# A change to a kernel

A Trainium2 kernel in raw Bass. Each change is traced through the code before it is run; then its result is given, and at the end why.

## The inputs

From the reference program:

~~~python
kernel_name = 'mk_seq_preln_d1_jaxref_r8_8492e7'
~~~

The reference program's inputs, by name, type and shape:

~~~text
L0_attn_x: float32 [2, 1024, 128]
L0_attn_h_filter: float32 [4, 128]
L0_attn_g_filter: float32 [4, 128]
L0_attn_h_synth: float32 [4, 128]
L0_attn_g_synth: float32 [4, 128]
L0_attn_norm_gamma: float32 [128]
L0_attn_norm_beta: float32 [128]
L0_ffn_gate_w: float32 [16, 128]
L0_ffn_up_w: float32 [16, 512, 128]
L0_ffn_up_b: float32 [16, 512]
L0_ffn_gw: float32 [16, 512, 128]
L0_ffn_gb: float32 [16, 512]
L0_ffn_down_w: float32 [16, 128, 512]
L0_ffn_down_b: float32 [16, 128]
L0_ffn_sh_gate_w: float32 [256, 128]
L0_ffn_sh_up_w: float32 [256, 128]
L0_ffn_sh_down_w: float32 [128, 256]
~~~

## The kernel

This version passes the check below. Parts that the changes do not touch are left out, as marked.

~~~python
from contextlib import ExitStack
import concourse.bass as bass
from concourse import mybir
ALU = mybir.AluOpType
ACT = mybir.ActivationFunctionType
AX = mybir.AxisListType
F32 = mybir.dt.float32
F16 = mybir.dt.float16
BF16 = mybir.dt.bfloat16
I32 = mybir.dt.int32
U32 = mybir.dt.uint32
P = 128
LN_EPS = 1e-5
ATTN_EPS = 1e-6
HEAD = 8
def wavelet_attention_moe(nc, x, packed, weights, shared, down_b, out):
    NB, SEQ, C = x.shape
    TOK = NB * SEQ
    E, _, KINDS, FT, _ = weights.shape
    SHT = shared.shape[1] // KINDS
    CAP = -(-TOK * 2 // E)
    BLK = TOK // 256
    BPB = BLK // NB
    NT = TOK // P
    N1, N2 = SEQ // 2, SEQ // 4
    ROW = C + E
    GBUF = 6
    CH = CAP // P
    BITS = 30
    HI = 16
    h_rows = nc.dram_tensor("h_rows", [TOK, ROW], F32)
    ctx = ExitStack()
    with ctx:
        ctx.enter_context(nc.allow_low_precision(reason="exact integers"))
        def sb(name, shape, dt=F32):
            return ctx.enter_context(nc.sbuf_tensor(name, shape, dt))
        def sem(name):
            return ctx.enter_context(nc.semaphore(name))
        bank = [ctx.enter_context(nc.psum_tensor(f"bank{i}", [P, 512], F32)) for i in range(8)]
        ident = sb("ident", [P, P])
        same8 = sb("same8", [P, P])
        same8_bf = sb("same8_bf", [P, P], BF16)
# ... lines 43 to 58 left out
        sh_wT = sb("sh_wT", [P, 6, P])
        x_tok = sb("x_tok", [P, NT, C])
        x1 = sb("x1", [P, NT, C])
# ... lines 62 to 65 left out
        at = [0]
        def carve(n, base=None):
            if base is not None:
                at[0] = base
            a = area[:, at[0]:at[0] + n]
            at[0] += n
            return a
# ... lines 73 to 79 left out
        one_hi = carve(2048, 0).bitcast(F16).rearrange("p (n a e) -> p n a e", a=HI, e=8)
        one_lo = carve(2048).bitcast(F16).rearrange("p (n b e) -> p n b e", b=HI, e=8)
        sel = carve(5 * 256).rearrange("p (k n) -> p k n", k=5)
        sh_hid = carve(2 * 512).rearrange("p (t n) -> p t n", t=2)
        slot_i = carve(3 * 256).bitcast(I32).rearrange("p (k n) -> p k n", k=3)
        slot_h = carve(256).bitcast(F16).rearrange("p (k n) -> p k n", k=2)
        ext = carve(256)
        score2 = carve(256)
# ... lines 88 to 93 left out
        l2f, expf, qf, vT = (flat_hT[:, 512 * k:512 * k + 512] for k in range(4))
        kT = flat_hrow[:, 0:512]
        down_b_bc = x_tok
        junk = sb("junk", [P, 256], BF16)
        sgate = sb("sgate", [P, 2, 512])
        SGB = 1024 // CAP
        sgate_e = sgate[:, :, :].rearrange("p t n -> p (t n)").rearrange("p (s n) -> p s n", n=CAP)
        UP_BANKS = [bank[i] for i in (0, 1, 2, 6, 7)]
        def up_bank(q):
            return UP_BANKS[q % len(UP_BANKS)]
# ... lines 104 to 107 left out
        shift = sb("shift", [P, NT])
        zsum = sb("zsum", [P, 2])
        cnt = sb("cnt", [P, 4], BF16)
        ibits = sb("ibits", [P, 4], I32)
        itab = sb("itab", [P, 32])
        itabT = sb("itabT", [HI, 256])
        rows = sb("rows", [P, 2, CH, 8], U32)
# ... lines 115 to 147 left out
        s_hnv = sem("s_hnv")
        s_hna = sem("s_hna")
# ... lines 150 to 168 left out
        s_cnt = sem("s_cnt")
        s_tot = sem("s_tot")
        s_shg = sem("s_shg")
        s_shu = sem("s_shu")
        s_shsil = sem("s_shsil")
        s_shhid = sem("s_shhid")
        s_shout = sem("s_shout")
        s_base = sem("s_base")
# ... lines 177 to 196 left out
        s_dve = sem("s_dve")
# ... lines 198 to 202 left out
        PHASE = ((1, 0), (0, 1), (1, 1), (0, 2))
        TAPS = (((0, 0), (1, 1), (2, 2)), ((3, 1), (4, 2)))
        def tap_sum(f, k):
            return (taps[:, 8 + 4 * f:9 + 4 * f], comb[:, f, 2:3], taps[:, 11 + 4 * f:12 + 4 * f],
                    comb[:, f, 0:1], comb[:, f, 1:2])[k]
        NORMS = [("x", 0), ("x", 1), ("t", 0), ("t", 1), ("x1", 0), ("t", 2), ("x1", 1), ("t", 3), ("x1", 2), ("x1", 3)]
        def norm_no(kind, g):
            return NORMS.index((kind, g)) + 1
        def norm_tiles_of(n):
            kind, g = NORMS[n - 1]
            return tiles(g) if kind == "x" else group(g)
        LAST = NT // 4 - 1
        def group(g):
            return slice(4 * g, 4 * g + 4)
        def psum_t(i):
            return bank[i // 4][:, (i % 4) * P:(i % 4 + 1) * P]
        def tiles(b):
            return slice(b * NT // NB, (b + 1) * NT // NB)
        PERIOD = 8
        def fill(it, plan):
            some = False
            for at_step, do in plan.items():
                n, off = divmod(it - at_step, PERIOD)
                if off == 0 and 0 <= n < LAST:
                    do(n)
                    some = True
            return some
        block = ctx.enter_context(nc.Block())
        @block.sync
        def _(sp):
            def load_x(b):
                sp.dma_start(x_tok[:, tiles(b), :].rearrange("p (k r) c -> p k (r c)", r=2),
                             x_v[:, b * BPB:(b + 1) * BPB, :]).then_inc(s_x[b], 16)
            load_x(0)
            sp.dma_start(consts[:, :], packed).then_inc(s_const, 16)
            load_x(1)
            sp.dma_start(sh_wT[:, :, :], shared).then_inc(s_shw, 16)
            for e in range(E):
                sp.dma_start(wT[:, e, :, :, :], weights[e]).then_inc(s_wT[e], 16)
            for b in range(NB):
                sp.wait_ge(s_hna, 2 * (b + 1))
                if b == NB - 1:
                    sp.wait_ge(s_hnv, 1)
                sp.wait_ge(s_hrow, 1)
                sp.dma_start(h_v[:, b * BPB:(b + 1) * BPB, :],
                             hrow[:, tiles(b), :].rearrange("p (k r) c -> p k (r c)", r=2)).then_inc(s_hstore, 16)
            sp.dma_start(down_b_bc[:, :, :].rearrange("p e c -> p (e c)"),
                         down_b.rearrange("e c -> (e c)").partition_broadcast(P)).then_inc(s_db_in, 16)
            for n in range(NT // 4):
                sp.wait_ge(s_base, n + 1)
                sp.dma_start(out_v[:, 2 * n:2 * n + 2, :],
                             x1[:, 4 * n:4 * n + 4, :].rearrange("p (k r) c -> p k (r c)", r=2)).then_inc(s_store, 16)
            sp.wait_ge(s_hstore, 16 * NB)
            sp.wait_ge(s_store, 16 * (NT // 4))
            sp.wait_ge(s_scat, 16 * CH * E)
        @block.gpsimd
        def _(pool):
            step = [0]
            def link(ins):
                step[0] += 1
                ins.then_inc(s_pool, 1)
                pool.wait_ge(s_pool, step[0])
# ... lines 265 to 289 left out
            pool.iota(token_no[:, :], pattern=[[1, 2], [256, BLK], [0, E]], base=0, channel_multiplier=2,
                      allow_small_or_imprecise_dtypes=True).then_inc(s_masks, 1)
            def norm_scale(n):
                w = norm_tiles_of(n)
                pool.wait_ge(s_stats, n)
                pool.tensor_tensor(rstd[:, w], var_eps[:, w], half_pow[:, w], ALU.pow).then_inc(s_rstd, 1)
# ... lines 296 to 300 left out
            for k, (r, o) in enumerate(PHASE):
                dst = part if k else acc
                link(pool.tensor_tensor(dst, xp[:, r, 1, o:o + N1], taps[:, 4 + k:5 + k].to_broadcast([P, N1]), ALU.mult))
                if k:
                    ins = pool.tensor_tensor(acc, acc, part, ALU.add)
                    if k < 3:
                        link(ins)
            ins.then_inc(s_h1p, 1)
            pool.wait_ge(s_xnv, NB)
            pool.wait_ge(s_xna, NB)
            pool.tensor_tensor(x_tok[:, :, :], x_tok[:, :, :],
                               beta_bc.unsqueeze(1).to_broadcast([P, NT, C]), ALU.add).then_inc(s_xb, 1)
            for n in range(3, len(NORMS) + 1):
                norm_scale(n)
            def gather(e):
                g, k = divmod(e, 8)
                if e % 8 == 0:
                    pool.wait_ge(s_rows, g + 1)
                if e >= GBUF:
                    pool.wait_ge(s_eo, CH * (e - GBUF + 1))
                for c in range(CH):
                    pool.indirect_dma_start(out=gath[:, e % GBUF, c, :], out_offset=None, in_=h_rows[:, :],
                                            in_offset=bass.IndirectOffsetOnAxis(ap=rows[:, g, c, k:k + 1], axis=0),
                                            ).then_inc(s_gath[e % GBUF], 16)
            def scatter(e):
                g, k = divmod(e, 8)
                if e == 0:
                    pool.wait_ge(s_store, 16 * (NT // 4))
                else:
                    pool.wait_ge(s_scat, 16 * CH * e)
                for c in range(CH):
                    pool.wait_ge(s_eo, CH * e + c + 1)
                    pool.indirect_dma_start(out=out_rows, in_=eo[:, e % 2, c, :], in_offset=None,
                                            out_offset=bass.IndirectOffsetOnAxis(ap=rows[:, g, c, k:k + 1], axis=0),
                                            compute_op=ALU.add).then_inc(s_scat, 16)
            pool.wait_ge(s_hstore, 16 * NB)
            for e in range(GBUF - 1):
                gather(e)
            for e in range(E):
                if e + GBUF - 1 < E:
                    gather(e + GBUF - 1)
                scatter(e)
        def weigh(act, e):
            act.wait_ge(s_eb, e + 1)
            for c in range(CH):
                act.activation(eo[:, e % 2, c, :], eo[:, e % 2, c, :], ACT.Copy,
                               scale=gath[:, e % GBUF, c, C + e:C + e + 1]).then_inc(s_eo, 1)
        @block.scalar
        def _(act):
            def diagonals(first, scales):
                for k, scale in enumerate(scales):
                    last = act.activation(diag[:, first + k, :], ident[:, :], ACT.Copy, scale=scale)
                last.then_inc(s_diag, 1)
            def norm_tiles(those, dst, src):
                for i in those:
                    last = act.activation(dst(i), src(i), ACT.Identity, bias=shift[:, i:i + 1],
                                          scale=rstd[:, i:i + 1])
                return last
            def norm_x(b):
                act.wait_ge(s_shift, b + 1)
                norm_tiles(range(8 * b + 1, 8 * b + 8, 2), lambda i: xn_tok[:, i, :],
                           lambda i: x_tok[:, i, :]).then_inc(s_xna, 1)
            def keep_xp(b, r):
                act.wait_ge(s_xnT, 2 * b + r + 1)
                act.copy(xp[:, r, b, 1:N1 + 1], bank[2 * b + r][:, :]).then_inc(s_xp, 1)
            act.wait_ge(s_ident, 1)
            act.wait_ge(s_const, 16)
# ... lines 368 to 384 left out
            act.wait_ge(s_qvT, 2)
            act.copy(kT[:, :], bank[7][:, :]).then_inc(s_kT, 1)
            act.wait_ge(s_attnT, 2)
            act.copy(ap_[:, 1, 1:N2 + 1], bank[7][:, 0:N2]).then_inc(s_apa, 1)
            for b in range(NB):
                act.wait_ge(s_up2, b + 1)
                act.copy(r1p[:, b, 2:N1 + 2:2], bank[5 + b][:, 0:N2]).then_inc(s_r1a, 1)
            def normalise_sum(g):
                act.wait_ge(s_shift, norm_no("t", g))
                norm_tiles(range(4 * g, 4 * g + 4), lambda i: x1[:, i, :], psum_t).then_inc(s_aff, 1)
            def features(g):
                act.wait_ge(s_shift, norm_no("x1", g))
                norm_tiles(range(4 * g, 4 * g + (2 if g == LAST else 4)), lambda i: hrow[:, i, 0:C],
                           lambda i: x1[:, i, :]).then_inc(s_hna, 1)
            def keep_hT(g):
                act.wait_ge(s_hTp, g + 1)
                act.copy(hT[:, group(g), :].rearrange("p i t -> p (i t)"), bank[6 + g % 2][:, :]).then_inc(s_hT, 1)
            normalise_sum(0)
            normalise_sum(1)
# ... lines 404 to 412 left out
            act.wait_ge(s_score, 1)
            act.copy(hrow[:, :, C:ROW].rearrange("p (k r) e -> p k r e", r=2),
                     sel[:, 0, :].rearrange("p (r e k) -> p k r e", r=2, e=E)).then_inc(s_hrow, 1)
            for n in range(4):
                for t in range(SHT):
                    act.wait_ge(s_shg, SHT * n + t + 1)
                    if n:
                        act.wait_ge(s_shhid, 4 * n)
                    act.activation(sgate[:, t, :], bank[t][:, :], ACT.Silu).then_inc(s_shsil, 1)
            for q in range(E * FT):
                e, j = divmod(q, FT)
                act.wait_ge(s_gu, q + 1)
                if q >= SGB:
# ... lines 426 to 432 left out
        def _(dve):
            step = [0]
            def link(ins):
                step[0] += 1
                ins.then_inc(s_dve, 1)
                dve.wait_ge(s_dve, step[0])
            def row_stats(n, src):
                w = norm_tiles_of(n)
                for i in range(w.start, w.stop):
                    last = dve.bn_stats(stats[:, i, :], src(i))
                link(last)
                for i in range(w.start, w.stop):
                    last = dve.bn_aggr(mean_var[:, i, :], stats[:, i, :])
                link(last)
                dve.tensor_scalar(var_eps[:, w], mean_var[:, w, 1], LN_EPS, None, ALU.add).then_inc(s_stats, 1)
            def norm_shift(n):
                w = norm_tiles_of(n)
                dve.wait_ge(s_rstd, n)
                dve.scalar_tensor_tensor(shift[:, w], mean_var[:, w, 0], -1.0, rstd[:, w], ALU.mult, ALU.mult).then_inc(s_shift, 1)
            def norm_tiles(those, dst, src):
                for i in those:
                    last = dve.tensor_scalar(dst(i), src(i), rstd[:, i:i + 1], shift[:, i:i + 1], ALU.mult, ALU.add)
                return last
# ... lines 456 to 484 left out
            def level2(dst, t0):
                link(dve.tensor_scalar(dst, l1p[:, :, 0:N1:2], taps[:, t0:t0 + 1], None, ALU.mult))
                for k in range(1, 4):
                    ins = dve.scalar_tensor_tensor(dst, l1p[:, :, k:k + N1:2], taps[:, t0 + k:t0 + k + 1], dst,
                                                   ALU.mult, ALU.add)
                    if k < 3:
                        link(ins)
                return ins
# ... lines 493 to 528 left out
            def x1_t(i):
                return x1[:, i, :]
            def stats_of_sum(g):
                dve.wait_ge(s_up1, g + 1)
                row_stats(norm_no("t", g), psum_t)
            def block_out(g):
                dve.wait_ge(s_aff, g + 1)
                link(dve.tensor_tensor(x1[:, group(g), :], x1[:, group(g), :],
                                       gamma_bc.unsqueeze(1).to_broadcast([P, 4, C]), ALU.mult))
                if g == 0:
                    dve.wait_ge(s_xb, 1)
                dve.tensor_tensor(x1[:, group(g), :], x1[:, group(g), :], x_tok[:, group(g), :], ALU.add).then_inc(s_x1b, 1)
            def stats_of_x1(g):
                dve.wait_ge(s_x1b, g + 1)
                row_stats(norm_no("x1", g), x1_t)
# ... lines 544 to 554 left out
            norm_shift(norm_no("x1", LAST))
            dve.wait_ge(s_shift, len(NORMS))
            norm_tiles(range(4 * LAST + 2, 4 * LAST + 4), lambda i: hrow[:, i, 0:C], x1_t).then_inc(s_hnv, 1)
            dve.wait_ge(s_scT, 1)
            link(dve.tensor_copy(score2[:, :].rearrange("p (t r) -> p r t", r=2),
                                 bank[5][:, 0:256].rearrange("p (r t) -> p r t", r=2)))
            thr, cand, inc = ibits[:, 0:1], ibits[:, 1:2], ibits[:, 2:3]
            dve.memset(thr, 0)
            link(dve.memset(cand, 1 << (BITS - 1)))
            def shared_hid(n, half, t):
                w = slice(256 * half, 256 * half + 256)
                dve.wait_ge(s_shsil, SHT * n + t + 1)
                dve.wait_ge(s_shu, SHT * n + t + 1)
                if n:
                    dve.wait_ge(s_shout, n)
                dve.tensor_tensor(sh_hid[:, t, w], bank[2 + t][:, w], sgate[:, t, w], ALU.mult).then_inc(s_shhid, 1)
            def shared_add(n, half):
                dve.wait_ge(s_shout, n + 1)
                x1_w = x1[:, 4 * n + 2 * half:4 * n + 2 * half + 2, :].rearrange("p i c -> p (i c)")
                ins = dve.tensor_tensor(x1_w, bank[4][:, 256 * half:256 * half + 256], x1_w, ALU.add)
                if half:
                    ins.then_inc(s_base, 1)
            for it in range(BITS):
                bit = BITS - 1 - it
                dve.tensor_scalar(junk[:, :], score2[:, :], cand.bitcast(F32), 0.0, ALU.is_ge, ALU.add,
                                  accum_out=cnt[:, 0:1]).then_inc(s_cnt, 1)
                fill(it, {2: lambda n: shared_hid(n, 0, 0), 4: lambda n: shared_hid(n, 0, 1),
                          5: lambda n: shared_hid(n, 1, 0), 6: lambda n: shared_hid(n, 1, 1),
                          10: lambda n: shared_add(n, 0), 11: lambda n: shared_add(n, 1)})
                dve.wait_ge(s_tot, it + 1)
                link(dve.tensor_scalar(inc, bank[5][:, 511:512], float(CAP), float(1 << bit), ALU.is_ge, ALU.mult))
                if bit:
                    link(dve.scalar_tensor_tensor(cand, inc, 1 << (bit - 1), thr, ALU.bitwise_or, ALU.bitwise_or))
                step[0] += 1
                dve.tensor_tensor(thr, thr, inc, ALU.bitwise_or).then_inc(s_dve, 1)
            dve.wait_ge(s_dve, step[0])
            gt, eq, scan_gt, scan_eq, slot_eq = (sel[:, k, :] for k in range(5))
            slot_gt = score2[:, :]
            thr_f = thr.bitcast(F32)
            dve.tensor_scalar(gt, score2[:, :], thr_f, 0.0, ALU.is_gt, ALU.add, accum_out=cnt[:, 1:2])
            dve.tensor_scalar(eq, score2[:, :], thr_f, 0.0, ALU.is_equal, ALU.add,
                              accum_out=cnt[:, 2:3]).then_inc(s_cnt, 1)
            dve.wait_ge(s_cnt, BITS + 1)
            dve.tensor_tensor_scan(scan_gt, gt, gt, 0.0, ALU.add, ALU.max)
            link(dve.tensor_tensor_scan(scan_eq, eq, eq, 0.0, ALU.add, ALU.max))
            dve.wait_ge(s_tot, BITS + 1)
            dve.scalar_tensor_tensor(slot_gt, scan_gt, bank[5][:, 510:511], gt, ALU.add, ALU.mult)
            dve.scalar_tensor_tensor(slot_eq, scan_eq, bank[5][:, 511:512], eq, ALU.add, ALU.mult).then_inc(s_pos, 1)
            dve.wait_ge(s_posT, 1)
            link(dve.tensor_scalar(slot_i[:, 0, :].rearrange("p (r k e) -> p r k e", r=2, k=BLK),
# ... lines 605 to 609 left out
            def one_hot(dst, k, g):
                part = slot_h[:, k, :].rearrange("p (n e) -> p n e", e=8)[:, g::2, :]
                for a in range(HI):
                    last = dve.tensor_scalar(dst[:, g::2, a, :], part, float(a), None, ALU.is_equal)
                return last
            def times_token(g):
                lo = one_lo[:, g::2, :, :]
                tok_g = token_no[:, :].rearrange("p (n e) -> p n e", e=8)[:, g::2, :]
                return dve.tensor_tensor(lo, lo, tok_g.unsqueeze(2).to_broadcast([P, NT, HI, 8]), ALU.mult)
            def own_expert(g):
                dve.wait_ge(s_tab, g + 1)
                link(dve.tensor_tensor(ext[:, 0:P].rearrange("p (b e) -> p b e", e=8),
                                       bank[6 + g][:, 0:P].rearrange("p (b e) -> p b e", e=8),
                                       pick[:, :].unsqueeze(1).to_broadcast([P, HI, 8]), ALU.mult))
                dve.tensor_reduce(itab[:, g * HI:(g + 1) * HI], ext[:, 0:P].rearrange("p (b e) -> p b e", e=8), AX.X,
                                  ALU.add).then_inc(s_itab, 1)
            def keep_table(g):
                dve.wait_ge(s_itT, g + 1)
                dve.tensor_copy(itabT[:, g * P:(g + 1) * P], bank[5][0:HI, 0:P]).then_inc(s_itTe, 1)
            def slot_rows(g):
                dve.wait_ge(s_spread, g + 1)
                link(dve.tensor_tensor(ext[:, P:2 * P].rearrange("p (g e a) -> p g e a", g=CH, e=8),
                                       bank[5][:, P:2 * P].rearrange("p (g a e) -> p g e a", g=CH, e=8),
                                       pick[:, :].unsqueeze(1).unsqueeze(1).to_broadcast([P, CH, 8, 8]), ALU.mult))
                dve.tensor_reduce(rows[:, g, :, :].rearrange("p c e -> p (c e)"),
                                  ext[:, P:2 * P].rearrange("p (m a) -> p m a", a=8), AX.X, ALU.add).then_inc(s_rows, 1)
            link(one_hot(one_lo, 1, 0))
            times_token(0)
# ... lines 638 to 642 left out
            one_hot(one_hi, 0, 1).then_inc(s_hot, 1)
            slot_rows(0)
            own_expert(1)
            shared_hid(LAST, 0, 0)
            keep_table(1)
            shared_hid(LAST, 0, 1)
            slot_rows(1)
            shared_hid(LAST, 1, 0)
            shared_hid(LAST, 1, 1)
            def keep_x(e):
                dve.wait_ge(s_xsT, e + 1)
                if e >= 2:
                    dve.wait_ge(s_gu, FT * (e - 1))
                dve.tensor_copy(xselT[:, e % 2, :], bank[5][:, 0:CAP]).then_inc(s_xs, 1)
            def add_bias(e):
                dve.wait_ge(s_dn, e + 1)
                if e >= 2:
                    dve.wait_ge(s_scat, 16 * CH * (e - 1))
                dve.tensor_tensor(eo[:, e % 2, :, :], bank[3 + e % 2][:, 0:CAP].rearrange("p (c d) -> p c d", c=CH),
                                  down_b_bc[:, e, :].unsqueeze(1).to_broadcast([P, CH, C]), ALU.add).then_inc(s_eb, 1)
            dve.wait_ge(s_db_in, 16)
            keep_x(0)
            shared_add(LAST, 0)
            shared_add(LAST, 1)
            for q in range(E * FT):
                e, j = divmod(q, FT)
                dve.wait_ge(s_sil, q + 1)
                if e >= 2:
                    dve.wait_ge(s_dn, e - 1)
                dve.scalar_tensor_tensor(hidden[:, e % 2, j, :], up_bank(q)[:, 0:CAP], biasT[:, 0, j, e:e + 1],
                                         sgate_e[:, q % SGB, :], ALU.add, ALU.mult).then_inc(s_hid, 1)
                if j == 1 and e > 0:
                    add_bias(e - 1)
# ... lines 676 to 679 left out
        def _(pe):
            pe.wait_ge(s_ident, 1)
            def stay_warm(n, spare):
                for _ in range(n):
                    pe.matmul(spare[:, 0:P], ident[:, :], ident[:, :], start=True, stop=True)
# ... lines 685 to 697 left out
            def place(n, t):
                blk, par = divmod(4 * n + t, 2)
                return blk // BPB, par, (blk % BPB) * P, bank[n][:, t * P:(t + 1) * P]
            def add_xn(n):
                pe.wait_ge(s_xp, 2 * (n // 2) + 2)
                for t in range(4):
                    b, par, m0, dst = place(n, t)
                    pe.matmul(dst, xp[:, par, b, m0 + 1:m0 + 1 + P], ident[:, :], start=(t == 0), stop=False,
                              skip_group_check=True)
            def synth(n, those, band, d0):
                for t in those:
                    b, par, m0, dst = place(n, t)
                    for k, o in TAPS[par]:
                        last = pe.matmul(dst, band[:, b, m0 + o:m0 + o + P], diag[:, d0 + k, :], start=False,
                                         stop=(d0 == 4 and o == 2), skip_group_check=True)
                return last
            def synth2_high(n, those=range(4)):
                if n // 2 == 0:
                    pe.wait_ge(s_h1a, 1)
                else:
                    pe.wait_ge(s_h1p, 1)
                pe.wait_ge(s_diag, 2)
                synth(n, those, h1p, 9)
            def synth2_low(n):
                pe.wait_ge(s_diag, 3)
                pe.wait_ge(s_r1v, n // 2 + 1)
                pe.wait_ge(s_r1a, n // 2 + 1)
                synth(n, range(4), r1p, 4).then_inc(s_up1, 1)
# ... lines 726 to 763 left out
            def synth1_odd(b, band, d0):
                for k, o in TAPS[1]:
                    last = pe.matmul(bank[5 + b][:, 0:N2], diag[:, d0 + k, :], band[:, b, o:o + N2],
                                     start=(d0 == 9 and k == 3), stop=(d0 == 4 and o == 2), skip_group_check=True)
                return last
# ... lines 769 to 781 left out
            def features_T(n):
                pe.wait_ge(s_hna, n + 1)
                if n == LAST:
                    pe.wait_ge(s_hnv, 1)
                if n >= 2:
                    pe.wait_ge(s_hT, n - 1)
                for t in range(4):
                    last = pe.transpose(bank[6 + n % 2][:, t * P:(t + 1) * P], hrow[:, 4 * n + t, 0:C], ident[:, :])
                last.then_inc(s_hTp, 1)
            def router(n):
                pe.wait_ge(s_hT, n + 1)
                for i in range(4 * n, 4 * n + 4):
                    blk, par = divmod(i, 2)
                    o = par * P + blk
                    last = pe.matmul(bank[4][:, o:par * P + P:BLK], hT[:, i, :], gate_wT, start=True, stop=True)
                return last
            WARM_T = (8, 8, 2, 4)
            WARM_I, WARM_E, WARM_S, WARM_L, WARM_C = 0, 0, 3, 3, 3
# ... lines 800 to 810 left out
                last = pe.transpose(bank[5][:, r * P:(r + 1) * P], sel[:, 0, r * P:(r + 1) * P], ident[:, :])
            last.then_inc(s_scT, 1)
            pe.wait_ge(s_masks, 1)
            def count(n, *pairs):
                pe.wait_ge(s_cnt, n)
                for k, (mask, col) in enumerate(pairs):
                    last = pe.matmul(bank[5][:, 511:512], mask[:, :], cnt[:, col:col + 1], start=(k == 0),
                                     stop=(k == len(pairs) - 1))
                last.then_inc(s_tot, 1)
            def shared_up(n, t, kind):
                if n:
                    pe.wait_ge(s_shhid, 4 * n)
                rhs = hT[:, 4 * n:4 * n + 4, :].rearrange("p i t -> p (i t)")
                pe.matmul(bank[2 * kind + t][:, :], sh_wT[:, 2 * kind + t, :], rhs, start=True,
                          stop=True).then_inc((s_shg, s_shu)[kind], 1)
            def shared_down(n, t):
                pe.wait_ge(s_shhid, 4 * n + 2 * (t // 2) + 2)
                if n:
                    pe.wait_ge(s_base, n)
                for k in range(SHT):
                    last = pe.matmul(bank[4][:, t * P:(t + 1) * P], sh_hid[:, k, t * P:(t + 1) * P], sh_wT[:, 4 + k, :],
                                     start=(k == 0), stop=(k == SHT - 1))
                if t == 3:
                    last.then_inc(s_shout, 1)
            stay_warm(WARM_C, bank[6])
            pe.wait_ge(s_shw, 16)
            pe.wait_ge(s_scT, 1)
            for it in range(BITS):
                count(it + 1, (same8_bf, 0))
                if not fill(it, {0: lambda n: shared_up(n, 0, 0), 1: lambda n: shared_up(n, 0, 1),
                                 2: lambda n: shared_up(n, 1, 0), 3: lambda n: shared_up(n, 1, 1),
                                 6: lambda n: shared_down(n, 0), 7: lambda n: shared_down(n, 1),
                                 8: lambda n: shared_down(n, 2), 9: lambda n: shared_down(n, 3)}):
                    stay_warm(WARM_S, bank[6])
            pe.wait_ge(s_cnt, BITS + 1)
            pe.matmul(bank[5][:, 510:511], earlier[:, :], cnt[:, 1:2], start=True, stop=True)
            pe.matmul(bank[5][:, 511:512], same8_bf[:, :], cnt[:, 1:2], start=True, stop=False)
            pe.matmul(bank[5][:, 511:512], earlier[:, :], cnt[:, 2:3], start=False, stop=True).then_inc(s_tot, 1)
            pe.wait_ge(s_pos, 1)
            for r in range(2):
                pe.matmul(bank[5][:, r * P:(r + 1) * P], score2[:, r:256:2], ident[:, :], start=True, stop=False)
                last = pe.matmul(bank[5][:, r * P:(r + 1) * P], sel[:, 4, r:256:2], ident[:, :], start=False, stop=True)
            last.then_inc(s_posT, 1)
            for t in range(SHT):
                shared_up(LAST, t, 0)
                shared_up(LAST, t, 1)
            stay_warm(WARM_I, bank[4])
            def table(g):
                pe.wait_ge(s_hot, g + 1)
                for i in range(NT):
                    n = 2 * i + g
                    last = pe.matmul(bank[6 + g][:, 0:P], one_hi[:, n, :, :].rearrange("p a e -> p (a e)"),
                                     one_lo[:, n, :, :].rearrange("p b e -> p (b e)"), start=(i == 0), stop=(i == NT - 1))
                last.then_inc(s_tab, 1)
            def turn_table(g):
                pe.wait_ge(s_itab, g + 1)
                pe.transpose(bank[5][0:HI, 0:P], itab[:, g * HI:(g + 1) * HI], ident[:, :]).then_inc(s_itT, 1)
            def spread(g):
                pe.wait_ge(s_itTe, g + 1)
                pe.matmul(bank[5][:, P:2 * P], sel_lo[:, :], itabT[:, g * P:(g + 1) * P], start=True,
                          stop=True).then_inc(s_spread, 1)
            table(0)
            turn_table(0)
            spread(0)
            table(1)
            pe.wait_ge(s_rows, 1)
            turn_table(1)
            spread(1)
            def turn_x(e):
                pe.wait_ge(s_gath[e % GBUF], 16 * CH * (e // GBUF + 1))
                if e == 0:
                    pe.wait_ge(s_rows, 2)
                else:
                    pe.wait_ge(s_xs, e)
                for c in range(CH):
                    last = pe.transpose(bank[5][:, c * P:(c + 1) * P], gath[:, e % GBUF, c, 0:C], ident[:, :])
                last.then_inc(s_xsT, 1)
            LAG = 3
            def down(q):
                e, j = divmod(q, FT)
                pe.wait_ge(s_hid, q + 1)
                if q == FT:
                    pe.wait_ge(s_base, NT // 4)
                if j == 0 and e >= 2:
                    pe.wait_ge(s_eb, e - 1)
# ... lines 896 to 899 left out
                if j == FT - 1:
                    last.then_inc(s_dn, 1)
            stay_warm(WARM_E, bank[3])
            for t in range(4):
                shared_down(LAST, t)
            turn_x(0)
            for q in range(E * FT):
                e, j = divmod(q, FT)
# ... lines 908 to 910 left out
                if q >= len(UP_BANKS):
                    pe.wait_ge(s_hid, q - len(UP_BANKS) + 1)
                pe.matmul(up_bank(q)[:, 0:CAP], wT[:, e, 0, j, :], xselT[:, e % 2, :], start=True, stop=True)
                pe.matmul(up_bank(q)[:, CAP:2 * CAP], wT[:, e, 1, j, :], xselT[:, e % 2, :], start=True,
                          stop=True).then_inc(s_gu, 1)
                if q >= LAG:
                    down(q - LAG)
# ... lines 918 to 921 left out
_OUTS = [((2, 1024, 128), 'float32')]
def _laid_out(inputs):
# ... lines 924 to 927 left out
    E, F, D = ffn("up_w").shape
# ... lines 929 to 941 left out
def kernel(**inputs):
# ... lines 943 to 948 left out
    for name, a in _laid_out(inputs).items():
        arrays[f"in_{name}_dram"] = a
        args.append(nc.dram_tensor(f"in_{name}_dram", a.shape, _mybir.dt.from_np(a.dtype), kind="ExternalInput").ap())
    for i, (shape, dtype) in enumerate(_OUTS):
        dt = _mybir.dt.from_np(_np.dtype(dtype))
        args.append(nc.dram_tensor(f"out_{i}_dram", shape, dt, kind="ExternalOutput").ap())
# ... lines 955 to 958 left out
~~~

## The check

Each version is built for the chip and then run in the instruction-level simulator with its race detector on. The run must end, and the outputs must be finite and agree with the reference within bounds. A version can fail by a data race, a semaphore race, a deadlock, NaN or inf, wrong values, a read of memory that it has not written, or a refusal by the build. The simulator fills memory that was never written with NaN and refuses most reads of bytes that still belong to an earlier tile.

## Change 1, to the kernel above

~~~diff
--- before.py
+++ after.py
@@ -9,6 +9,7 @@
 BF16 = mybir.dt.bfloat16
 I32 = mybir.dt.int32
 U32 = mybir.dt.uint32
+U16 = mybir.dt.uint16
 P = 128
 LN_EPS = 1e-5
 ATTN_EPS = 1e-6
@@ -27,6 +28,7 @@
     GBUF = 6
     CH = CAP // P
     BITS = 30
+    LOW = 14
     HI = 16
     h_rows = nc.dram_tensor("h_rows", [TOK, ROW], F32)
     ctx = ExitStack()
@@ -80,7 +82,9 @@
         one_hi = carve(2048, 0).bitcast(F16).rearrange("p (n a e) -> p n a e", a=HI, e=8)
         one_lo = carve(2048).bitcast(F16).rearrange("p (n b e) -> p n b e", b=HI, e=8)
         sel = carve(5 * 256).rearrange("p (k n) -> p k n", k=5)
-        sh_hid = carve(2 * 512).rearrange("p (t n) -> p t n", t=2)
+        key = carve(3 * 128).bitcast(U16).rearrange("p (k n) -> p k n", k=3)
+        bits = carve(512).bitcast(I32).rearrange("p (k n) -> p k n", k=2)
+        carve(128)
         slot_i = carve(3 * 256).bitcast(I32).rearrange("p (k n) -> p k n", k=3)
         slot_h = carve(256).bitcast(F16).rearrange("p (k n) -> p k n", k=2)
         ext = carve(256)
@@ -94,7 +98,7 @@
         l2f, expf, qf, vT = (flat_hT[:, 512 * k:512 * k + 512] for k in range(4))
         kT = flat_hrow[:, 0:512]
         down_b_bc = x_tok
-        junk = sb("junk", [P, 256], BF16)
+        junk = sb("junk", [P, 3, 256], BF16)
         sgate = sb("sgate", [P, 2, 512])
         SGB = 1024 // CAP
         sgate_e = sgate[:, :, :].rearrange("p t n -> p (t n)").rearrange("p (s n) -> p s n", n=CAP)
@@ -108,7 +112,10 @@
         shift = sb("shift", [P, NT])
         zsum = sb("zsum", [P, 2])
         cnt = sb("cnt", [P, 4], BF16)
-        ibits = sb("ibits", [P, 4], I32)
+        search = sb("search", [P, 16])
+        sh_hid = sb("sh_hid", [P, 2, 2, 512])
+        sh_up = sb("sh_up", [P, 2, 512])
+        sh_down = sb("sh_down", [P, 512])
         itab = sb("itab", [P, 32])
         itabT = sb("itabT", [HI, 256])
         rows = sb("rows", [P, 2, CH, 8], U32)
@@ -170,6 +177,8 @@
         s_tot = sem("s_tot")
         s_shg = sem("s_shg")
         s_shu = sem("s_shu")
+        s_shdn = sem("s_shdn")
+        s_shupe = sem("s_shupe")
         s_shsil = sem("s_shsil")
         s_shhid = sem("s_shhid")
         s_shout = sem("s_shout")
@@ -218,15 +227,8 @@
             return bank[i // 4][:, (i % 4) * P:(i % 4 + 1) * P]
         def tiles(b):
             return slice(b * NT // NB, (b + 1) * NT // NB)
-        PERIOD = 8
-        def fill(it, plan):
-            some = False
-            for at_step, do in plan.items():
-                n, off = divmod(it - at_step, PERIOD)
-                if off == 0 and 0 <= n < LAST:
-                    do(n)
-                    some = True
-            return some
+        ROUNDS = [b for b in range(BITS - LOW - 2, -1, -2)] + [b for b in range(LOW - 2, -1, -2)]
+        PERIOD = 5
         block = ctx.enter_context(nc.Block())
         @block.sync
         def _(sp):
@@ -312,6 +314,21 @@
                                beta_bc.unsqueeze(1).to_broadcast([P, NT, C]), ALU.add).then_inc(s_xb, 1)
             for n in range(3, len(NORMS) + 1):
                 norm_scale(n)
+            def shared_add(n):
+                pool.wait_ge(s_shdn, n + 1)
+                x1_n = x1[:, group(n), :].rearrange("p i c -> p (i c)")
+                pool.tensor_tensor(x1_n, sh_down[:, :], x1_n, ALU.add).then_inc(s_base, 1)
+            pool.wait_ge(s_hna, LAST + 1)
+            pool.wait_ge(s_hnv, 1)
+            for n in range(LAST + 1):
+                for t in range(SHT):
+                    pool.wait_ge(s_shsil, SHT * n + t + 1)
+                    pool.wait_ge(s_shupe, SHT * n + t + 1)
+                    if n >= 2:
+                        pool.wait_ge(s_shout, n - 1)
+                    pool.tensor_tensor(sh_hid[:, n % 2, t, :], sh_up[:, t, :], sgate[:, t, :], ALU.mult).then_inc(s_shhid, 1)
+                if n:
+                    shared_add(n - 1)
             def gather(e):
                 g, k = divmod(e, 8)
                 if e % 8 == 0:
@@ -336,6 +353,8 @@
             pool.wait_ge(s_hstore, 16 * NB)
             for e in range(GBUF - 1):
                 gather(e)
+                if e == 1:
+                    shared_add(LAST)
             for e in range(E):
                 if e + GBUF - 1 < E:
                     gather(e + GBUF - 1)
@@ -413,12 +432,22 @@
             act.wait_ge(s_score, 1)
             act.copy(hrow[:, :, C:ROW].rearrange("p (k r) e -> p k r e", r=2),
                      sel[:, 0, :].rearrange("p (r e k) -> p k r e", r=2, e=E)).then_inc(s_hrow, 1)
-            for n in range(4):
+            def keep_down(n):
+                act.wait_ge(s_shout, n + 1)
+                if n:
+                    act.wait_ge(s_base, n)
+                act.copy(sh_down[:, :], bank[4][:, :]).then_inc(s_shdn, 1)
+            for n in range(LAST + 1):
                 for t in range(SHT):
+                    if n:
+                        act.wait_ge(s_shhid, SHT * (n - 1) + t + 1)
                     act.wait_ge(s_shg, SHT * n + t + 1)
-                    if n:
-                        act.wait_ge(s_shhid, 4 * n)
                     act.activation(sgate[:, t, :], bank[t][:, :], ACT.Silu).then_inc(s_shsil, 1)
+                    act.wait_ge(s_shu, SHT * n + t + 1)
+                    act.copy(sh_up[:, t, :], bank[2 + t][:, :]).then_inc(s_shupe, 1)
+                if n:
+                    keep_down(n - 1)
+            keep_down(LAST)
             for q in range(E * FT):
                 e, j = divmod(q, FT)
                 act.wait_ge(s_gu, q + 1)
@@ -558,46 +587,54 @@
             dve.wait_ge(s_scT, 1)
             link(dve.tensor_copy(score2[:, :].rearrange("p (t r) -> p r t", r=2),
                                  bank[5][:, 0:256].rearrange("p (r t) -> p r t", r=2)))
-            thr, cand, inc = ibits[:, 0:1], ibits[:, 1:2], ibits[:, 2:3]
-            dve.memset(thr, 0)
-            link(dve.memset(cand, 1 << (BITS - 1)))
-            def shared_hid(n, half, t):
-                w = slice(256 * half, 256 * half + 256)
-                dve.wait_ge(s_shsil, SHT * n + t + 1)
-                dve.wait_ge(s_shu, SHT * n + t + 1)
-                if n:
-                    dve.wait_ge(s_shout, n)
-                dve.tensor_tensor(sh_hid[:, t, w], bank[2 + t][:, w], sgate[:, t, w], ALU.mult).then_inc(s_shhid, 1)
-            def shared_add(n, half):
-                dve.wait_ge(s_shout, n + 1)
-                x1_w = x1[:, 4 * n + 2 * half:4 * n + 2 * half + 2, :].rearrange("p i c -> p (i c)")
-                ins = dve.tensor_tensor(x1_w, bank[4][:, 256 * half:256 * half + 256], x1_w, ALU.add)
-                if half:
-                    ins.then_inc(s_base, 1)
-            for it in range(BITS):
-                bit = BITS - 1 - it
-                dve.tensor_scalar(junk[:, :], score2[:, :], cand.bitcast(F32), 0.0, ALU.is_ge, ALU.add,
-                                  accum_out=cnt[:, 0:1]).then_inc(s_cnt, 1)
-                fill(it, {2: lambda n: shared_hid(n, 0, 0), 4: lambda n: shared_hid(n, 0, 1),
-                          5: lambda n: shared_hid(n, 1, 0), 6: lambda n: shared_hid(n, 1, 1),
-                          10: lambda n: shared_add(n, 0), 11: lambda n: shared_add(n, 1)})
-                dve.wait_ge(s_tot, it + 1)
-                link(dve.tensor_scalar(inc, bank[5][:, 511:512], float(CAP), float(1 << bit), ALU.is_ge, ALU.mult))
+            high, low1, both = (key[:, k, :] for k in range(3))
+            link(dve.tensor_scalar(bits[:, 0, :], score2[:, :].bitcast(I32), LOW, None, ALU.arith_shift_right))
+            dve.tensor_copy(high, bits[:, 0, :])
+            thr, reached, cand, base, ktab = (search[:, a:b] for a, b in ((0, 1), (1, 2), (2, 5), (5, 8), (8, 11)))
+            dve.memset(thr, 0.0)
+            for k in range(3):
+                dve.memset(cand[:, k:k + 1], float((k + 1) << ROUNDS[0]))
+                last = dve.memset(ktab[:, k:k + 1], float(k + 1))
+            link(last)
+            keys = high
+            for r, bit in enumerate(ROUNDS):
+                for k in range(3):
+                    last = dve.tensor_scalar(junk[:, k, :], keys, cand[:, k:k + 1], 0.0, ALU.is_ge, ALU.add,
+                                             accum_out=cnt[:, k:k + 1])
+                last.then_inc(s_cnt, 1)
+                if r == 0:
+                    link(dve.tensor_scalar(bits[:, 1, :], score2[:, :].bitcast(I32), (1 << LOW) - 1, None, ALU.bitwise_and))
+                    dve.tensor_scalar(low1, bits[:, 1, :], 1.0, None, ALU.add)
                 if bit:
-                    link(dve.scalar_tensor_tensor(cand, inc, 1 << (bit - 1), thr, ALU.bitwise_or, ALU.bitwise_or))
+                    link(dve.scalar_tensor_tensor(base, ktab, float(1 << (bit - 2)), thr.to_broadcast([P, 3]), ALU.mult, ALU.add))
+                dve.wait_ge(s_tot, r + 1)
+                link(dve.tensor_scalar(search[:, 11:14], bank[5][:, 509:512], float(CAP), 0.0, ALU.is_ge, ALU.add,
+                                       accum_out=reached))
+                if bit:
+                    link(dve.scalar_tensor_tensor(cand, reached.to_broadcast([P, 3]), float(1 << bit), base, ALU.mult, ALU.add))
+                ins = dve.scalar_tensor_tensor(thr, reached, float(1 << bit), thr, ALU.mult, ALU.add)
                 step[0] += 1
-                dve.tensor_tensor(thr, thr, inc, ALU.bitwise_or).then_inc(s_dve, 1)
-            dve.wait_ge(s_dve, step[0])
+                ins.then_inc(s_dve, 1)
+                if not bit:
+                    dve.wait_ge(s_dve, step[0])
+                    if keys is high:
+                        dve.tensor_scalar(junk[:, 0, :], high, thr, float(1 << (LOW + 1)), ALU.is_gt, ALU.mult)
+                        link(dve.scalar_tensor_tensor(both, high, thr, low1, ALU.is_equal, ALU.mult))
+                        dve.tensor_tensor(both, both, junk[:, 0, :], ALU.max)
+                        dve.memset(thr, 1.0)
+                        for k in range(3):
+                            last = dve.memset(cand[:, k:k + 1], float(((k + 1) << ROUNDS[r + 1]) + 1))
+                        link(last)
+                        keys = both
             gt, eq, scan_gt, scan_eq, slot_eq = (sel[:, k, :] for k in range(5))
             slot_gt = score2[:, :]
-            thr_f = thr.bitcast(F32)
-            dve.tensor_scalar(gt, score2[:, :], thr_f, 0.0, ALU.is_gt, ALU.add, accum_out=cnt[:, 1:2])
-            dve.tensor_scalar(eq, score2[:, :], thr_f, 0.0, ALU.is_equal, ALU.add,
+            dve.tensor_scalar(gt, both, thr, 0.0, ALU.is_gt, ALU.add, accum_out=cnt[:, 1:2])
+            dve.tensor_scalar(eq, both, thr, 0.0, ALU.is_equal, ALU.add,
                               accum_out=cnt[:, 2:3]).then_inc(s_cnt, 1)
-            dve.wait_ge(s_cnt, BITS + 1)
+            dve.wait_ge(s_cnt, len(ROUNDS) + 1)
             dve.tensor_tensor_scan(scan_gt, gt, gt, 0.0, ALU.add, ALU.max)
             link(dve.tensor_tensor_scan(scan_eq, eq, eq, 0.0, ALU.add, ALU.max))
-            dve.wait_ge(s_tot, BITS + 1)
+            dve.wait_ge(s_tot, len(ROUNDS) + 1)
             dve.scalar_tensor_tensor(slot_gt, scan_gt, bank[5][:, 510:511], gt, ALU.add, ALU.mult)
             dve.scalar_tensor_tensor(slot_eq, scan_eq, bank[5][:, 511:512], eq, ALU.add, ALU.mult).then_inc(s_pos, 1)
             dve.wait_ge(s_posT, 1)
@@ -643,12 +680,8 @@
             one_hot(one_hi, 0, 1).then_inc(s_hot, 1)
             slot_rows(0)
             own_expert(1)
-            shared_hid(LAST, 0, 0)
             keep_table(1)
-            shared_hid(LAST, 0, 1)
             slot_rows(1)
-            shared_hid(LAST, 1, 0)
-            shared_hid(LAST, 1, 1)
             def keep_x(e):
                 dve.wait_ge(s_xsT, e + 1)
                 if e >= 2:
@@ -662,8 +695,6 @@
                                   down_b_bc[:, e, :].unsqueeze(1).to_broadcast([P, CH, C]), ALU.add).then_inc(s_eb, 1)
             dve.wait_ge(s_db_in, 16)
             keep_x(0)
-            shared_add(LAST, 0)
-            shared_add(LAST, 1)
             for q in range(E * FT):
                 e, j = divmod(q, FT)
                 dve.wait_ge(s_sil, q + 1)
@@ -811,38 +842,37 @@
                 last = pe.transpose(bank[5][:, r * P:(r + 1) * P], sel[:, 0, r * P:(r + 1) * P], ident[:, :])
             last.then_inc(s_scT, 1)
             pe.wait_ge(s_masks, 1)
-            def count(n, *pairs):
+            def count(n):
                 pe.wait_ge(s_cnt, n)
-                for k, (mask, col) in enumerate(pairs):
-                    last = pe.matmul(bank[5][:, 511:512], mask[:, :], cnt[:, col:col + 1], start=(k == 0),
-                                     stop=(k == len(pairs) - 1))
-                last.then_inc(s_tot, 1)
+                pe.matmul(bank[5][:, 509:512], same8_bf[:, :], cnt[:, 0:3], start=True, stop=True).then_inc(s_tot, 1)
             def shared_up(n, t, kind):
                 if n:
-                    pe.wait_ge(s_shhid, 4 * n)
+                    pe.wait_ge((s_shsil, s_shupe)[kind], SHT * (n - 1) + t + 1)
                 rhs = hT[:, 4 * n:4 * n + 4, :].rearrange("p i t -> p (i t)")
                 pe.matmul(bank[2 * kind + t][:, :], sh_wT[:, 2 * kind + t, :], rhs, start=True,
                           stop=True).then_inc((s_shg, s_shu)[kind], 1)
             def shared_down(n, t):
-                pe.wait_ge(s_shhid, 4 * n + 2 * (t // 2) + 2)
+                pe.wait_ge(s_shhid, SHT * (n + 1))
                 if n:
-                    pe.wait_ge(s_base, n)
+                    pe.wait_ge(s_shdn, n)
                 for k in range(SHT):
-                    last = pe.matmul(bank[4][:, t * P:(t + 1) * P], sh_hid[:, k, t * P:(t + 1) * P], sh_wT[:, 4 + k, :],
+                    last = pe.matmul(bank[4][:, t * P:(t + 1) * P], sh_hid[:, n % 2, k, t * P:(t + 1) * P], sh_wT[:, 4 + k, :],
                                      start=(k == 0), stop=(k == SHT - 1))
                 if t == 3:
                     last.then_inc(s_shout, 1)
             stay_warm(WARM_C, bank[6])
             pe.wait_ge(s_shw, 16)
             pe.wait_ge(s_scT, 1)
-            for it in range(BITS):
-                count(it + 1, (same8_bf, 0))
-                if not fill(it, {0: lambda n: shared_up(n, 0, 0), 1: lambda n: shared_up(n, 0, 1),
-                                 2: lambda n: shared_up(n, 1, 0), 3: lambda n: shared_up(n, 1, 1),
-                                 6: lambda n: shared_down(n, 0), 7: lambda n: shared_down(n, 1),
-                                 8: lambda n: shared_down(n, 2), 9: lambda n: shared_down(n, 3)}):
+            for r in range(len(ROUNDS)):
+                count(r + 1)
+                n, part = divmod(r, PERIOD)
+                if n < LAST and part < 4:
+                    shared_up(n, part // 2, part % 2)
+                    if n:
+                        shared_down(n - 1, part)
+                else:
                     stay_warm(WARM_S, bank[6])
-            pe.wait_ge(s_cnt, BITS + 1)
+            pe.wait_ge(s_cnt, len(ROUNDS) + 1)
             pe.matmul(bank[5][:, 510:511], earlier[:, :], cnt[:, 1:2], start=True, stop=True)
             pe.matmul(bank[5][:, 511:512], same8_bf[:, :], cnt[:, 1:2], start=True, stop=False)
             pe.matmul(bank[5][:, 511:512], earlier[:, :], cnt[:, 2:3], start=False, stop=True).then_inc(s_tot, 1)
@@ -851,9 +881,9 @@
                 pe.matmul(bank[5][:, r * P:(r + 1) * P], score2[:, r:256:2], ident[:, :], start=True, stop=False)
                 last = pe.matmul(bank[5][:, r * P:(r + 1) * P], sel[:, 4, r:256:2], ident[:, :], start=False, stop=True)
             last.then_inc(s_posT, 1)
-            for t in range(SHT):
-                shared_up(LAST, t, 0)
-                shared_up(LAST, t, 1)
+            for t in range(4):
+                shared_down(LAST - 1, t)
+                shared_up(LAST, t // 2, t % 2)
             stay_warm(WARM_I, bank[4])
             def table(g):
                 pe.wait_ge(s_hot, g + 1)
@@ -872,6 +902,8 @@
             table(0)
             turn_table(0)
             spread(0)
+            for t in range(4):
+                shared_down(LAST, t)
             table(1)
             pe.wait_ge(s_rows, 1)
             turn_table(1)
@@ -900,8 +932,6 @@
                 if j == FT - 1:
                     last.then_inc(s_dn, 1)
             stay_warm(WARM_E, bank[3])
-            for t in range(4):
-                shared_down(LAST, t)
             turn_x(0)
             for q in range(E * FT):
                 e, j = divmod(q, FT)
~~~

### Trace

**Step 1. Hunks in order.**
- U16 and LOW = 14 are added.
- The area's 1024-word `sh_hid` becomes `key` (3×256 u16), `bits` (2×256 i32) and a 128-word gap.
- `junk` grows to three rows. `ibits` becomes `search` [P,16]. New tensors are `sh_hid` [P,2,2,512], `sh_up`, `sh_down`.
- New semaphores are `s_shdn` and `s_shupe`. `fill` is replaced by `ROUNDS` and PERIOD = 5.
- Pool takes the gate×up product and `shared_add`. ACT copies banks 2, 3 to `sh_up` and bank 4 to `sh_down`.
- DVE searches two bits per round with three candidates and drops `shared_hid`/`shared_add`.
- PE counts into bank 5 columns 509:512 and moves `shared_up`/`shared_down`.

**Step 2. Sizes.** With TOK 2048 and two groups of eight experts, E = 16, CAP = 256, CH = 2, NT = 16, LAST = 3, SHT = 2. The carve gives 384 + 512 + 128 = 1024 words, so later offsets stay. 384 words are 768 u16 and 512 words are two rows of 256 i32. The new tensors add 8 + 4 + 2 KiB and `junk` adds 1 KiB. Most allocations are left out, so no total can be formed.

**Step 3. Is the two-stage search right?** `ROUNDS` is 14,12,...,0 (8 rounds) and then 12,...,0 (7 rounds), 15 in all. A score of at most 1.0 is 0x3F800000, and shifted by 14 it is 65024, which fits u16. In round 0, `cand` is 1,2,3 << 14 and `reached` counts how many totals are at least CAP. `base` is `ktab`·2^12 + old thr, and `cand` is `reached`·2^14 + base. The new thr is `reached`·2^14 + thr. This is consistent. In the second stage, keys above thr become 32768, equal keys become low+1 (at most 16384) and others 0. thr starts at 1 and the candidates at (k+1)·4096+1. A row count of at most 256 is exact in bf16. Values hold.

**Step 4. Do counts and bank 5 agree?** DVE raises `s_cnt` once per round and once at the end, to 16. PE waits r+1 and then `len(ROUNDS) + 1` = 16. `s_tot` reaches 16, as DVE expects. PE's matmul in round r+1 waits for a `s_cnt` that comes after DVE's bank 5 read of round r, and ACT does not use bank 5 here. Operands: bf16 × bf16 into fp32 PSUM, and one PSUM input on DVE. These are legal.

**Step 5. Shared pipeline, deadlock?** For n=0, rounds 0..3 issue the four `shared_up` with (t,kind) = (0,0),(0,1),(1,0),(1,1). ACT gives s_shsil 1, s_shupe 1, then 2, 2. Pool gives s_shhid 1, 2.
For n=1, round 5: up waits s_shsil≥1 and `shared_down(0,0)` waits s_shhid≥2. Round 8 gives s_shout 1. ACT's `keep_down(0)` follows the n=1 copies and gives s_shdn 1; Pool's `shared_add(0)` gives s_base 1.
For n=2, round 10: down(1) waits s_shhid≥4 and s_shdn≥1, both reachable. Round 13 gives s_shout 2.
For n=3: `shared_down(2,0)` waits s_shhid≥6 and s_shdn≥2. Those need up(2) from rounds 10..13, already issued. `shared_down(3)` comes after `spread(0)` and waits s_shhid≥8 and s_shdn≥3. `keep_down(2)` needs s_shout 3 and s_base 2. Pool then issues gather 0 and 1 on s_rows≥1, which `slot_rows(0)` gives, and then `shared_add(3)`. No cycle.

**Step 6. Reuse of the shared buffers.** In the shared loop, for n > 0, `sgate` and `sh_up` are rewritten only after `act.wait_ge(s_shhid, SHT * (n - 1) + t + 1)`. `sh_hid[n % 2]` is rewritten after `pool.wait_ge(s_shout, n - 1)`. `sh_down` is guarded by s_base n, and bank 4 by s_shdn n. `x1` is changed by Pool only after s_hna 4 and s_hnv 1, which cover its readers. Expert writes to banks 0..4 follow PE's s_shhid≥8 wait, or s_base≥4 for bank 4. Each reuse has its guard.

**Step 7. Waits removed with `shared_hid`.** DVE once waited on s_shsil, which ordered ACT's copy from `sel[:, 0, :]` before DVE writes `gt` there. Is that order lost? `shared_up(1,0,0)` on PE waits s_shsil≥1, which follows the ACT copy in a strict FIFO queue, and DVE then waits for a later s_tot. The order survives through PE.

**Step 8. Dependent DVE pairs inside a round.** The shift, low bits, `reached`, `cand` and the building of `both` are each followed by `link` before their reader. The thr update is different:
`ins = dve.scalar_tensor_tensor(thr, reached, ...)`, `ins.then_inc(s_dve, 1)`, with a wait only under `if not bit`.
Follow round 0 (bit 14): the `cand` link waits for its own step, then thr is written with an increment and no wait. Round 1 (bit 12) issues three counts, which read `cand` and raise s_cnt. `r == 0` is false, so no link runs. Next comes
`link(dve.scalar_tensor_tensor(base, ktab, float(1 << (bit - 2)), thr.to_broadcast([P, 3]), ...))`.
`link` waits after this instruction, not before it. The s_tot wait is also later. Does anything make DVE wait for the thr write before this read? No line does.

**Step 9. Was this open before?** In the old loop the thr write also lacked an immediate wait, but `link(... inc ...)` ran before the `cand` instruction read thr, and its s_dve target included the thr increment. Moving `base` ahead of s_tot and of that link removes the cover. It recurs in each later round with bit > 0: rounds 1..6 and 9..13. Rounds 0 and 8 read a thr from a linked memset.

**Step 10. How strong is it?** The Trainium skill's VectorE page says the DRAIN does not make a same-engine read-after-write safe. It also says one intervening DVE op removed the stale reads on silicon, and three counts intervene here, so the values would probably be right. For a detector that orders accesses by semaphores, the write and the read of `search[:, 0:1]` are unordered. The code around it waits on its own semaphores before such reads, as in `dve.wait_ge(s_shift, len(NORMS))` and `dve.wait_ge(s_cnt, len(ROUNDS) + 1)`.

**Step 11. Weighing.** Arithmetic, semaphore counts, PSUM reuse and progress close. The one open place is the read of thr in round 1, present on every schedule. The forecast is a data race on thr within the DVE queue. The doubt is whether the detector takes queue order with intervening instructions as enough.

Verdict before the run: it fails with a data race (chance of passing: 35 in 100).

### Result

The version failed with a data race.

~~~text
RaceCondition: Single-core race (core 0)
READ(search) without proper synchronization with prior op WRITE(search) which is DVE instruction #191, but this READ is only synchronized with DVE instructions through #190.
Prior Instruction I-1130 : DVE TensorScalarPtr wait:S[s_dve]>=51 out=[dt.float32@search_set:[[16, 128], [1, 1]]] in=[dt.float32@search_set+1:[[16, 128], [1, 1]], 16384, dt.float32@search_set:[[16, 128], [1, 1]]] op0=AluOpType.mult reverse0=False op1=AluOpType.add reverse1=False apply_transpose=False is_tensor_scalar_addr=False is_scalar_tensor_tensor=True is_tensor_tensor_scan=False negate_second_output=False  update:S[s_dve]++1
Current Instruction I-1134 : DVE TensorScalarPtr out=[dt.float32@search_set+5:[[16, 128], [1, 3]]] in=[dt.float32@search_set+8:[[16, 128], [1, 3]], 1024, dt.float32@search_set:[[16, 128], [0, 3]]] op0=AluOpType.mult reverse0=False op1=AluOpType.add reverse1=False apply_transpose=False is_tensor_scalar_addr=False is_scalar_tensor_tensor=True is_tensor_tensor_scan=False negate_second_output=False  update:S[s_dve]++1
~~~

## Trying a fix

Steps 8 and 9 found it: #191 is the bit-14 `thr` write (16384, `search` column 0), and I-1134 is the bit-12 `base` read (1024), ordered only through #190. `base` needs a wait on `thr`'s increment; placed there, it leaves the counts ahead.

~~~diff
--- before.py
+++ after.py
@@ -607,4 +607,5 @@
                     dve.tensor_scalar(low1, bits[:, 1, :], 1.0, None, ALU.add)
                 if bit:
+                    dve.wait_ge(s_dve, step[0])
                     link(dve.scalar_tensor_tensor(base, ktab, float(1 << (bit - 2)), thr.to_broadcast([P, 3]), ALU.mult, ALU.add))
                 dve.wait_ge(s_tot, r + 1)
~~~

`step[0]` already counts the `thr` increment, so every `base` read now follows it; in rounds 0 and 8 the wait is already met. No semaphore count or memory size changes, and the wait needs only earlier DVE work. In bit-0 rounds the `reached` link covers `thr`. The remaining risk is a fault after round 1 that this stop hid, in the second stage or the shared pipeline, whose left-out neighbours cannot be checked. Chance of passing: 82 in 100.

The patched version passed the check.

The pass shows that the detector accepts the `base` reads with this wait and that it reported no second fault; the patched version was not run on a chip. The patch cures the fault with a real order. In rounds 0 and 8 the wait is already met, so there it adds nothing. `base` stays ahead of the `s_tot` wait, and nothing of the change is undone. The printed loop shows no other place to mend.

## Why change 1 failed

The deciding rule is the checker's: on DVE, a read after a write needs a semaphore wait that is met only once the write has completed, or an explicit drain between the two. Before the change, the `link` on `inc` gave `thr` that wait. The Trainium skill says that the DRAIN does not make such a read safe, but that one intervening DVE op removed the stale reads measured. Three intervene here, so likely only the checker objects.

The trace in hindsight. The forecast was right, and step 8 decided it by following `thr` from round 0's update to round 1's `base` read. Step 9 correctly names what covered the old loop, and its rounds 1..6 and 9..13 are 11 in all. Step 11's "The one open place" names only the first of them.

Step 3's "A score of at most 1.0" rests on lines left out, and step 6 partly on left-out expert and `x1` lines. The result settles step 11's doubt: queue order with three instructions between is not enough for the detector. The pass of the patched version, with this wait as its sole difference from the failing one, supports steps 3 to 7 in the simulator.

To carry over. When a raw Bass change moves a read earlier on the same engine, check that an explicit drain or some semaphore wait before the new position covers the write: the wait's target includes the increment of the writer or of a later compute instruction on that engine, directly or through another engine's wait. A helper that waits after its own instruction does not protect that instruction's inputs.
